# A change to a kernel

A Trainium2 kernel in raw Bass. Each change is traced through the code before it is run; then its result is given, and at the end why.

## The inputs

From the reference program:

~~~python
kernel_name = 'mk_audio_tower_d1_tok_aud1d1024_r4_bf751c'
~~~

The reference program's inputs, by name, type and shape:

~~~text
x: float32 [8, 120000]
L0_tok_W: float32 [256, 80]
L0_tok_b: float32 [256]
L0_tok_ln_gamma: float32 [256]
L0_tok_ln_beta: float32 [256]
L0_attn_Wq: float32 [256, 256]
L0_attn_bq: float32 [256]
L0_attn_Wk: float32 [256, 256]
L0_attn_bk: float32 [256]
L0_attn_Wv: float32 [256, 256]
L0_attn_bv: float32 [256]
L0_attn_Wo: float32 [256, 256]
L0_attn_bo: float32 [256]
L0_ffn_clip_x: float32 [1]
L0_ffn_clip_down: float32 [1]
L0_ffn_w_gate: float32 [704, 256]
L0_ffn_w_up: float32 [704, 256]
L0_ffn_w_down: float32 [256, 704]
~~~

## The kernel

This version passes the check below. Parts that the changes do not touch are left out, as marked.

~~~python
from contextlib import ExitStack
import concourse.bass as bass
from concourse import mybir
F32 = mybir.dt.float32
BF16 = mybir.dt.bfloat16
ALU = mybir.AluOpType
ACT = mybir.ActivationFunctionType
AX = mybir.AxisListType
B, RF, D, H, I = 8, 80, 256, 16, 704
L = 120000 // RF
DH = D // H
P = 128
KB = D // P
T = 125
NT = 4
CH = T * NT
NC = L // CH
NG = B * NC
# ... lines 19 to 33 left out
QBUF = 4
# ... lines 35 to 37 left out
IB = -(-I // P)
ROWS = [min(P, I - P * i) for i in range(IB)]
FULL = I // P
SLOTS = 1 + NOFF
GROUPS = -(-SLOTS // 2)
PARTS = 3
HALVES = (slice(0, 4), slice(4, GROUPS))
RESIDENT = 8
SPILLED = NG - RESIDENT
LN_EPS = 1e-5
QMAX = 127.0
MAGIC = 1.5 * 2.0 ** 23
def later(n):
    return not isinstance(n, int) or n > 0
# ... lines 52 to 61 left out
def audio_tower(nc, x, tok_w, tok_b, ln_g, ln_b, wq, bq, wk, bk, wv, bv, wo, bo,
                clip_x, clip_down, w_gate, w_up, w_down, out):
    h2_dram = nc.dram_tensor("h2_scratch", (B * L, D), F32).ap()
    hid_dram = nc.dram_tensor("hidden_scratch", (SPILLED * P, FULL * CH), F32).ap()
    tail_dram = nc.dram_tensor("hidden_tail_scratch", (SPILLED * ROWS[-1], CH), F32).ap()
    ctx = ExitStack()
    with ctx:
        def sb(name, shape, dt=F32, where=ctx):
            return where.enter_context(nc.sbuf_tensor(name, shape, dt))
        def sem(name):
# ... lines 72 to 87 stand in the diff
            return sb_(name, shape, dt, mem)
# ... lines 89 to 104 stand in the diff
        head_sum = sb("head_sum", [P, 2, 32])
        minus_half = sb("minus_half", [T, NT])
        x_in = sb("x_in", [T, NC, NT, RF])
# ... lines 108 to 126 left out
        qk = sb("qk", [P, QBUF, KB, CH])
        sc = sb("sc", [P, 2, CH])
# ... lines 129 to 136 left out
        w3T = sb("w3T", [2 * PARTS * H, GROUPS, NT, P], BF16)
        spread_sel = sb("spread_sel", [2 * PARTS * H, 2, KB, P], BF16)
# ... lines 139 to 148 stand in the diff
        s_load = sem("weights_loaded")
        s_const = sem("constants_made")
# ... lines 151 to 207 left out
        s_rst2 = sem("rstd_two_kept")
        s_xh2 = sem("h2_normed")
# ... lines 210 to 215 stand in the diff
            @block.sync
            def _(sp):
                for n, src in zip("qkvo", (wq, wk, wv, wo)):
                    sp.dma_start(raw_w[n][:, :, :], src.rearrange("(k p) c -> p k c", p=P)).then_inc(s_load, 16)
                sp.dma_start(raw_tok[:, :, :], tok_w.rearrange("(k p) c -> p k c", p=P)).then_inc(s_load, 16)
                sp.dma_start(tokT[RF:RF + 1, :], tok_b.rearrange("(a c) -> a c", a=1)).then_inc(s_load, 16)
                for dst, src in ((bias_qk[:, 0, :], bq), (bias_qk[:, 1, :], bk), (bias_v[:, :], bv)):
                    sp.dma_start(dst, src.rearrange("(k p) -> p k", p=P),
# ... lines 224 to 227 left out
                def load_x(b, c):
                    g = NC * b + c
                    if later(g - NC + 1):
                        sp.wait_ge(s_xtr, g - NC + 1)
                    src = x[bass.ds(g, 1), :].rearrange("a (t p r) -> p (a t) r", t=NT, p=T)
                    sp.dma_start(x_in[:, c, :, :], src).then_inc(s_x[c], 16)
                def store_h2(b, c, par):
                    g = NC * b + c
                    sp.wait_ge(s_h2, g + 1)
                    dst = h2_dram[bass.ds(g * CH, CH), :].rearrange("(t p) d -> p t d", p=T)
                    sp.dma_start(dst, h[:, par, NT * c:NT * c + NT, :]).then_inc(s_h2out[par][c], 16)
# ... lines 239 to 245 stand in the diff
                    for u in range(2):
                        b, par = 2 * i + (1 + u), 1 - u
                        loads(b + 1)
# ... lines 249 to 254 left out
                for par in range(2):
                    for c in range(NC):
                        sp.wait_ge(s_h2out[par][c], 16 * B // 2)
            @block.tensor
            def _(pe):
# ... lines 260 to 262 left out
                for i, n in enumerate("qkvo"):
                    if later(i - 1):
                        pe.wait_ge(s_wcp, i - 1)
                    bank = (pA, pS, pA, pS)[i]
                    for ob in range(KB):
                        for kb in range(KB):
                            mm = nc.tensor.transpose(bank[:, kb, ob * P:(ob + 1) * P],
                                                     raw_w[n][:, ob, kb * P:(kb + 1) * P], ident[:, :])
                    mm.then_inc(s_wtr, 1)
                for ob in range(KB):
                    mm = nc.tensor.transpose(pW[0:RF, 0, ob * P:(ob + 1) * P], raw_tok[:, ob, :], ident[:, :])
                mm.then_inc(s_wtr, 1)
                for o in range(KB):
                    for kb in range(KB):
                        mm = nc.tensor.matmul(pV[:, 0, 2 * o:2 * o + 2], permute[:, kb, o, :], bias_qk[:, :, kb],
                                              start=(kb == 0), stop=(kb == KB - 1))
                mm.then_inc(s_wtr, 1)
                pe.wait_ge(s_wcp, 6)
                def transpose_x(b, c, par):
                    g = NC * b + c
                    pe.wait_ge(s_x[c], 16 * (b + 1))
                    for t in range(NT):
                        mm = nc.tensor.transpose(pA[0:RF, 0, t * T:(t + 1) * T], x_in[:, c, t, :],
                                                 ident[0:T, 0:T])
                    mm.then_inc(s_xtr, 1)
                def tokenize(b, c, par):
                    g = NC * b + c
                    pe.wait_ge(s_xcp, g + 1)
                    for t in range(NT):
                        mm = nc.tensor.matmul(pA[0:T, t // 2, (t % 2) * D:(t % 2 + 1) * D],
# ... lines 293 to 295 left out
                def transpose_xn(b, c, par):
# ... lines 297 to 300 left out
                    for kb in range(KB):
                        for t in range(NT):
                            mm = nc.tensor.transpose(pA[:, kb, t * T:(t + 1) * T],
# ... lines 304 to 418 left out
                def output(b, c, par, tiles):
                    g = NC * b + c
                    pe.wait_ge(s_at, g + 1)
                    for t in tiles:
                        for kb in range(KB):
                            mm = nc.tensor.matmul(pV[0:T, t // 2, (t % 2) * D:(t % 2 + 1) * D],
                                                  attnT[:, kb, t * T:(t + 1) * T], wT["o"][:, kb, :],
                                                  start=(kb == 0), stop=(kb == KB - 1))
                    mm.then_inc(s_wo, 1)
                def slot(b, c, par):
# ... lines 429 to 449 left out
                    else:
                        transpose_scores(*now)
                        pe.wait_ge(s_diff, 1)
                        transpose_x(*coming)
# ... lines 454 to 460 stand in the diff
                        pe.wait_ge(s_kvq, 6 * (c - 1))
                    transpose_x(0, c, 0)
# ... lines 463 to 489 left out
            def _(act):
                for i, n in enumerate("qkvo"):
                    act.wait_ge(s_wtr, i + 1)
                    for kb in range(KB):
                        dst, src = wT[n][:, kb, :], (pA, pS, pA, pS)[i][:, kb, 0:D]
                        if n in "qk":
                            dst = dst.rearrange("p (o h d) -> p h o d", o=KB, h=H)
                            src = src.rearrange("p (h o d) -> p h o d", h=H, o=KB)
                        last = nc.scalar.activation(dst, src, ACT.Copy)
                    last.then_inc(s_wcp, 1)
                act.wait_ge(s_wtr, 5)
                act.wait_ge(s_load, 16 * NLOAD)
                nc.scalar.activation(tokT[0:RF, :], pW[0:RF, 0, 0:D], ACT.Copy).then_inc(s_wcp, 1)
# ... lines 503 to 514 left out
                def tokenize(b, c, par):
# ... lines 516 to 520 left out
                    for t in range(NT):
                        last = nc.scalar.activation(y[:, t, :], pA[0:T, t // 2, (t % 2) * D:(t % 2 + 1) * D],
# ... lines 523 to 622 left out
                def copy_attention(b, c, par):
# ... lines 624 to 627 left out
                    nc.scalar.activation(attnT[:, :, :], pV[:, :, 0:CH], ACT.Copy).then_inc(s_at, 1)
                def normalize_h2(b, c, par):
# ... lines 630 to 634 left out
                    for t in range(NT):
                        last = nc.scalar.activation(xh2[:, t, :], h[:, par, NT * c + t, :], ACT.Identity,
                                                    scale=rstd["two"][:, t:t + 1], bias=shift["two"][:, t:t + 1])
                    last.then_inc(s_xh2, 1)
                def slot(b, c, par, turn):
# ... lines 640 to 664 left out
                    split_weights(*now, 2)
                    if soon:
# ... lines 667 to 673 stand in the diff
                    if c:
                        copy_xn(0, c - 1, 0)
# ... lines 676 to 692 left out
                normalize_h2(*chunk(*end, -1))
                copy_attention(*end)
# ... lines 695 to 701 stand in the diff
                nc.vector.memset(vT[:, :, :, 0:PAD], 0.0).then_inc(s_zero, 1)
                dve.wait_ge(s_load, 16 * NLOAD)
                dve.wait_ge(s_zero, 2)
                def moments(n, g, src):
                    for t in range(NT):
                        last = nc.vector.bn_stats(stats[n][:, t, :], src(t))
                    last.then_inc(s_stat[n], 1)
# ... lines 709 to 718 left out
                    nc.vector.scalar_tensor_tensor(between[n][:, :], apart[n][:, :], 0.25, apart[n][:, :],
                                                   ALU.mult, ALU.mult).then_inc(s_mv[n], 1)
# ... lines 721 to 727 left out
                def scale_rows(b, c, par):
                    g = NC * b + c
                    def rows(v):
                        return v[:, :].unsqueeze(1).to_broadcast([T, NT, D])
                    dve.wait_ge(s_y, g + 1)
                    nc.vector.tensor_tensor(y[:, :, :], y[:, :, :], rows(gamma), ALU.mult).then_inc(s_yg, 1)
                    dve.wait_ge(s_yg, g + 1)
                    nc.vector.tensor_tensor(y[:, :, :], y[:, :, :], rows(beta), ALU.add).then_inc(s_yb, 1)
# ... lines 736 to 798 left out
                def residual(b, c, par):
# ... lines 800 to 802 left out
                    rows = h[:, par, NT * c:NT * c + NT, :]
                    nc.vector.tensor_tensor(rows, pV[0:T, :, :].rearrange("p a (t d) -> p (a t) d", t=2), rows,
                                            ALU.add).then_inc(s_h2, 1)
# ... lines 806 to 810 left out
                    nc.vector.tensor_copy(h2_negmean[:, bass.ds(NT * g, NT)], negmean["two"][:, :])
                def absmax(b, c, par):
                    g = NC * b + c
                    dve.wait_ge(s_pow["two"], g + 1)
                    nc.vector.tensor_copy(h2_rstd[:, bass.ds(NT * g, NT)], rstd["two"][:, :]).then_inc(s_rst2, 1)
                    dve.wait_ge(s_xh2, g + 1)
                    nc.vector.tensor_reduce(h2_absmax[:, bass.ds(g, 1)], xh2[:, :, :], AX.XY, ALU.max,
                                            apply_absolute_value=True).then_inc(s_amax, 1)
                def slot(b, c, par):
# ... lines 820 to 843 left out
                    if coming:
# ... lines 845 to 854 stand in the diff
                    for u in range(2):
# ... lines 856 to 869 left out
            def _(pool):
                nc.gpsimd.memset(ident[:, :], 0.0).then_inc(s_const, 1)
                nc.gpsimd.memset(head_sum[:, :, :], 1.0).then_inc(s_const, 1)
                nc.gpsimd.memset(permute[:, :, :, :], 0.0).then_inc(s_const, 1)
# ... lines 874 to 995 left out
                rstds("two", NG - 2)
# ... lines 997 to 1021 stand in the diff
        clip = sb("clip", [P, 2])
# ... lines 1023 to 1025 left out
        xmax_part = sb("xmax_part", [P, 1])
# ... lines 1027 to 1031 left out
        x_scale = sb("x_scale", [P, 1])
# ... lines 1033 to 1035 left out
        gate_scale = sb("gate_scale", [P, IB])
        up_scale = sb("up_scale", [P, IB])
        quant = sb("quant", [T, NG * NT])
        hid_max = sb("hid_max", [P, NG])
        h2 = sb("h2", [T, 2, NT, D])
        quant_shift = sb("quant_shift", [T, NG * NT])
        qb = sb("qb", [T, 2, NT])
# ... lines 1043 to 1048 stand in the diff
        res = sb("res", [T, 2, NT, D])
# ... lines 1050 to 1061 stand in the diff
        s_all = sem("global_max")
        s_h2 = [sem(f"h2_loaded_{n}") for n in range(2)]
# ... lines 1064 to 1070 stand in the diff
        s_g = sem("gate_product")
# ... lines 1072 to 1077 stand in the diff
        s_hc = sem("hidden_clipped")
        s_hi = sem("hidden_integer")
        s_dn = sem("down_product")
        s_os = sem("output_scaled")
        s_res = sem("output_ready")
# ... lines 1083 to 1090 stand in the diff
        def hid_of(g):
            return hid_dram[bass.ds(g * P, P), :].rearrange("p (i n) -> p i n", i=FULL)
        def tail_of(g):
            return tail_dram[bass.ds(g * ROWS[-1], ROWS[-1]), :]
        def first_pass(eng, body):
            for g in range(2):
                body(g, g, 0, g, NG - 1 - g)
# ... lines 1098 to 1105 left out
        def second_pass(eng, body):
# ... lines 1107 to 1111 left out
            with eng.Fori(RESIDENT // 2, NG // 2 - 1) as i:
                for u in range(2):
                    body(2 * i + u, u, i, 2 * i + (u - RESIDENT), u, 2)
            for n in range(NG - 2, NG):
                body(n, n % 2, n // 2, n - RESIDENT, n % 2, NG - 1 - n)
        def hid_at(place, rows=P, blocks=slice(0, IB)):
            at = place if isinstance(place, int) else bass.ds(place, 1)
            v = hid[0:rows, at, blocks, :]
            return v if isinstance(place, int) else v.rearrange("p a i n -> p (a i) n")
# ... lines 1121 to 1131 stand in the diff
                def load_h2(g, buf):
                    if later(g - 1):
# ... lines 1134 to 1140 stand in the diff
                    load_h2(g, g % 2)
                with sp.Fori(2, SPILLED // 2 + 2) as i:
# ... lines 1143 to 1145 left out
                for g in range(SPILLED + 4, NG):
                    load_h2(g, g % 2)
                def load_hidden(n, buf, g):
                    if later(n - RESIDENT - 1):
                        sp.wait_ge(s_hi, n - 1)
                    sp.dma_start(hid[:, buf, 0:FULL, :], hid_of(g)).then_inc(s_hld[buf], 16)
                    sp.dma_start(hid[0:ROWS[-1], buf, FULL, :], tail_of(g)).then_inc(s_hld[buf], 16)
                def load_h2_again(n, buf, g):
                    if later(n - 1):
                        sp.wait_ge(s_res, n - 1)
                    sp.dma_start(h2[:, buf, :, :], rows_of(g)).then_inc(s_h2b[buf], 16)
                def put(n, buf, g):
                    sp.wait_ge(s_res, n + 1)
# ... lines 1159 to 1164 stand in the diff
                    sp.wait_ge(s_hst[buf], 16 * SPILLED)
                    load_hidden(RESIDENT + buf, buf, buf)
                with sp.Fori(1, RESIDENT // 2) as i:
# ... lines 1168 to 1170 left out
                put(RESIDENT - 2, 0, NG - 2)
# ... lines 1172 to 1178 left out
                with sp.Fori(RESIDENT // 2 + 2, NG // 2) as i:
                    for u in range(2):
                        load_hidden(2 * i + u, u, 2 * i + (u - RESIDENT))
                        put(2 * i + (u - 3), 1 - u, 2 * i + (u - 3 - RESIDENT))
                        load_h2_again(2 * i + (u - 1), 1 - u, 2 * i + (u - 1 - RESIDENT))
                put(NG - 3, 1, NG - 3 - RESIDENT)
                load_h2_again(NG - 1, 1, NG - 1 - RESIDENT)
                for n in range(NG - 2, NG):
                    put(n, n % 2, n - RESIDENT)
                for buf in range(2):
# ... lines 1189 to 1220 stand in the diff
                        pe.wait_ge(s_xcp, g - 1)
                    for kb in range(KB):
                        for t in range(NT):
                            mm = nc.tensor.transpose(pT[buf][:, kb, t * P:t * P + T],
                                                     xi[:, buf, t, kb * P:(kb + 1) * P], ident16[0:T, 0:T])
                    mm.then_inc(s_xt, 1)
                def gate_up(g, buf, k, place, follow):
                    pe.wait_ge(s_xcp, g + 1)
                    for i in range(IB):
                        m = ROWS[i]
                        for bank, weights, used, done in ((pG, gateT, s_silu, s_g), (pU, upT, s_hid, s_u)):
                            if later(IB * g + i - 2):
                                pe.wait_ge(used, IB * g + i - 2)
                            for kb in range(KB):
                                mm = nc.tensor.matmul(bank[0:m, i % 3, 0:CH], weights[:, kb, i * P:i * P + m],
                                                      xiT[:, buf, kb, :], start=(kb == 0), stop=(kb == KB - 1))
                            mm.then_inc(done, 1)
# ... lines 1238 to 1241 left out
                pe.wait_ge(s_silu, IB * NG)
                pe.wait_ge(s_hid, IB * NG)
                def down(n, buf, k, g, place, follow):
# ... lines 1245 to 1247 left out
                    bank = (pG, pU)[buf]
                    for t in range(NT):
                        for i in range(IB):
                            m = ROWS[i]
                            mm = nc.tensor.matmul(bank[0:T, t // 2, (t % 2) * D:(t % 2 + 1) * D],
                                                  hi[0:m, buf, i, t * T:(t + 1) * T], downT[0:m, i, :],
                                                  start=(i == 0), stop=(i == IB - 1))
                    mm.then_inc(s_dn, 1)
# ... lines 1256 to 1276 stand in the diff
                    act.wait_ge(s_h2[buf], 16 * (k + 1))
                    act.wait_ge(s_pick, g + 1)
                    if later(g - 1):
                        act.wait_ge(s_xi, g - 1)
                    for t in range(NT):
                        last = nc.scalar.activation(xs[:, buf, t, :], h2[:, buf, t, :], ACT.Identity,
                                                    scale=qs[:, buf, t:t + 1], bias=qb[:, buf, t:t + 1])
                    last.then_inc(s_xs, 1)
                def copy_x(g, buf):
                    act.wait_ge(s_xt, g + 1)
                    if later(IB * (g - 1)):
                        act.wait_ge(s_u, IB * (g - 1))
                    nc.scalar.activation(xiT[:, buf, :, :].rearrange("p k (t n) -> p k t n", t=NT),
                                         pT[buf][:, :, :].rearrange("p k (t n) -> p k t n", t=NT)[:, :, :, 0:T],
                                         ACT.Copy).then_inc(s_xcp, 1)
                def silus(g, buf, k, place, follow):
                    for i in range(IB):
                        m = ROWS[i]
                        act.wait_ge(s_g, IB * g + i + 1)
                        if later(IB * g + i - 1):
                            act.wait_ge(s_hid, IB * g + i - 1)
                        nc.scalar.activation(silu[0:m, i % 2, :], pG[0:m, i % 3, 0:CH], ACT.Silu,
                                             scale=gate_scale[0:m, i:i + 1]).then_inc(s_silu, 1)
# ... lines 1300 to 1308 left out
                def scale(n, buf, k, g, place, follow):
                    if isinstance(place, int) and place < 2:
                        act.wait_ge(s_hld[buf], 32 * (k + (1 - RESIDENT // 2)))
                    v = hid_at(place)
                    nc.scalar.activation(v, v, ACT.Copy, scale=h_inv[:, :], bias=MAGIC).then_inc(s_hx, 1)
                act.wait_ge(s_hmax, NG)
                second_pass(act, scale)
            @block.vector
            def _(dve):
                step = [0]
                def link(ins):
# ... lines 1320 to 1350 stand in the diff
                                            ).then_inc(s_sc, 1)
                    dve.wait_ge(s_sc, seen + 1)
                    nc.vector.tensor_scalar(s[:, :], s0[:, :], 1.0 / QMAX, None, ALU.mult).then_inc(s_sc, 1)
                    dve.wait_ge(s_sc, seen + 2)
                    nc.vector.reciprocal(inv[:, :], s[:, :]).then_inc(s_sc, 1)
# ... lines 1356 to 1364 stand in the diff
                nc.vector.tensor_tensor(quant_shift[:, :], h2_negmean[:, :], quant[:, :], ALU.mult).then_inc(s_sc, 1)
                def round_x(g, buf):
# ... lines 1367 to 1369 left out
                    nc.vector.tensor_scalar(xi[:, buf, :, :], xs[:, buf, :, :], MAGIC, MAGIC, ALU.add, ALU.subtract
                                            ).then_inc(s_xi, 1)
                def hidden(g, buf, k, place, follow):
                    if isinstance(place, int) and place < 2 and later(k):
                        dve.wait_ge(s_hst[buf], 32 * k)
                    for i in range(IB):
                        m = ROWS[i]
                        dve.wait_ge(s_u, IB * g + i + 1)
                        dve.wait_ge(s_silu, IB * g + i + 1)
                        nc.vector.scalar_tensor_tensor(hid_at(place, m, slice(i, i + 1))[:, 0, :] if not isinstance(place, int)
                                                       else hid[0:m, place, i, :], pU[0:m, i % 3, 0:CH],
                                                       up_scale[0:m, i:i + 1], silu[0:m, i % 2, :],
                                                       ALU.mult, ALU.mult).then_inc(s_hid, 1)
                    if follow >= 2:
                        round_x(g + 2, buf)
                    dve.wait_ge(s_hid, IB * (g + 1))
                    nc.vector.tensor_reduce(hid_max[:, bass.ds(g, 1)], hid_at(place), AX.XY, ALU.max,
# ... lines 1387 to 1392 stand in the diff
                scale(hmax_part, hmax, 1, hs0, h_scale, h_inv, SCALES)
                nc.vector.tensor_scalar(out_scale[:, :], down_scale[:, :], h_scale[0:T, :], None, ALU.mult
                                        ).then_inc(s_sc, SCALES - 3)
                dve.wait_ge(s_sc, 2 * SCALES)
                def to_integers(n, buf, place):
# ... lines 1398 to 1404 left out
                    nc.vector.tensor_scalar(hi[:, buf, :, :], v, MAGIC, None, ALU.subtract).then_inc(s_hi, 1)
                def finish(n, buf, k):
                    bank = (pG, pU)[buf]
# ... lines 1408 to 1410 left out
                    for a in range(2):
                        last = nc.vector.tensor_tensor(res[:, buf, 2 * a:2 * a + 2, :],
                                                       bank[0:T, a, :].rearrange("p (t d) -> p t d", t=2),
                                                       out_scale[:, :].unsqueeze(1).to_broadcast([T, 2, D]), ALU.mult)
                    last.then_inc(s_os, 1)
# ... lines 1416 to 1421 left out
                        finish(n - 1, 1 - buf, k - 1 + buf)
                second_pass(dve, output)
# ... lines 1424 to 1429 stand in the diff
                pool.wait_ge(s_sc, SCALES)
                def pick(g, buf):
# ... lines 1432 to 1445 left out
                def add(n, buf, k, g, place, follow):
# ... lines 1447 to 1470 left out
~~~

## The check

Each version is built for the chip and then run in the instruction-level simulator with its race detector on. The run must end, and the outputs must be finite and agree with the reference within bounds. A version can fail by a data race, a semaphore race, a deadlock, NaN or inf, wrong values, a read of memory that it has not written, or a refusal by the build. The simulator fills memory that was never written with NaN and refuses most reads of bytes that still belong to an earlier tile. The race detector takes semaphore waits and drains, with what follows from them, as order. Queue order serves between TensorE's matmuls and transposes, except in the row-tile case below; on another engine it does not order a compute instruction's write after an earlier compute instruction's read, whatever the distance. It also counts as data races, when nothing orders them, two engines on one PSUM bank and 32-partition quadrant, reads included; two matmuls from different row tiles of one tiling mode into one bank and quadrant; and two Pool instructions in which different Q7 cores both read or both write the same 16 partitions, the cores being counted from each operand's start partition. A wait on an engine's compute instruction covers its earlier compute instructions. Most reads of SBUF or PSUM bytes last written under another tensor's name are refused, padding included.

## Change 1, to the kernel above

~~~diff
--- before.py
+++ after.py
@@ -72,16 +72,17 @@
             return ctx.enter_context(nc.semaphore(name))
         ident = sb("ident", [P, P])
         ident16 = sb("ident16", [P, P], BF16)
-        ones = sb("ones", [P, P])
         h2_negmean = sb("h2_negmean", [T, NG * NT])
         h2_rstd = sb("h2_rstd", [T, NG * NT])
         h2_absmax = sb("h2_absmax", [T, NG])
-        attention_phase(nc, ctx, sb, sem, ident, ident16, ones, h2_negmean, h2_rstd, h2_absmax, h2_dram,
-                        x, tok_w, tok_b, ln_g, ln_b, wq, bq, wk, bk, wv, bv, wo, bo)
-        ffn_phase(nc, ctx, sb, sem, ident, ident16, ones, h2_negmean, h2_rstd, h2_absmax, h2_dram,
-                  hid_dram, tail_dram, clip_x, clip_down, w_gate, w_up, w_down, out)
-def attention_phase(nc, ctx, sb_, sem, ident, ident16, ones, h2_negmean, h2_rstd, h2_absmax, h2_dram,
-                    x, tok_w, tok_b, ln_g, ln_b, wq, bq, wk, bk, wv, bv, wo, bo):
+        ffn_w = {"g": sb("gateT", [P, KB, I], BF16), "u": sb("upT", [P, KB, I], BF16), "d": sb("downT", [P, IB, D], BF16)}
+        ffn_scale = {"g": sb("scale_g", [P, IB]), "u": sb("scale_u", [P, IB]), "d": sb("scale_d", [P, KB])}
+        attention_phase(nc, ctx, sb, sem, ident, ident16, h2_negmean, h2_rstd, h2_absmax, h2_dram,
+                        ffn_w, ffn_scale, w_gate, w_up, w_down, x, tok_w, tok_b, ln_g, ln_b, wq, bq, wk, bk, wv, bv, wo, bo)
+        ffn_phase(nc, ctx, sb, sem, ident, ident16, h2_negmean, h2_rstd, h2_absmax, h2_dram,
+                  hid_dram, tail_dram, ffn_w, ffn_scale, clip_x, clip_down, out)
+def attention_phase(nc, ctx, sb_, sem, ident, ident16, h2_negmean, h2_rstd, h2_absmax, h2_dram,
+                    ffn_w, ffn_scale, w_gate, w_up, w_down, x, tok_w, tok_b, ln_g, ln_b, wq, bq, wk, bk, wv, bv, wo, bo):
     mem = ExitStack()
     with mem:
         def sb(name, shape, dt=F32):
@@ -89,16 +90,16 @@
         wvp = sb("wvp", [P, VBUF, 2, KB, CH])
         raw_w = {n: wvp[:, 0, :, :, :].rearrange("p a k n -> p (a k n)")[:, i * KB * D:(i + 1) * KB * D]
                  .rearrange("p (k d) -> p k d", k=KB) for i, n in enumerate("qkvo"[:3])}
-        raw_w["o"] = wvp[:, 1, :, :, :].rearrange("p a k n -> p (a k n)")[:, 0:KB * D].rearrange(
-            "p (k d) -> p k d", k=KB)
+        spare = wvp[:, 1, :, :, :].rearrange("p a k n -> p (a k n)")
+        raw_w["o"] = spare[:, 0:KB * D].rearrange("p (k d) -> p k d", k=KB)
+        permute = spare[:, KB * D:KB * D + KB * KB * P].rearrange("p (k o c) -> p k o c", k=KB, o=KB)
+        raw_tok = spare[:, KB * D + KB * KB * P:KB * D + KB * KB * P + KB * RF].rearrange("p (k r) -> p k r", k=KB)
         wT = {n: sb(f"w{n}T", [P, KB, D]) for n in "qkvo"}
-        raw_tok = sb("raw_tok", [P, KB, RF])
         tokT = sb("tokT", [RF + 1, D])
         bias_qk = sb("bias_qk", [P, 2, KB])
         bias_v = sb("bias_v", [P, KB])
         bias_k = sb("bias_k", [P, KB])
         bias_q = sb("bias_q", [P, KB])
-        permute = sb("permute", [P, KB, KB, P])
         gamma = sb("gamma", [T, D])
         beta = sb("beta", [T, D])
         bo_row = sb("bo_row", [T, D])
@@ -139,10 +140,21 @@
         wv0 = sb("wv0", [P, KB, CH])
         attnT = sb("attnT", [P, KB, CH])
         xh2 = sb("xh2", [T, NT, D])
+        spare = qk[:, :, :, :].rearrange("p a k n -> p (a k n)")
+        ffn_raw = {"g": spare[:, 0:IB * D].rearrange("p (i c) -> p i c", i=IB),
+                   "u": spare[:, IB * D:2 * IB * D].rearrange("p (i c) -> p i c", i=IB),
+                   "d": wvp[:, 2, :, :, :].rearrange("p a k n -> p (a k n)")[:, 0:KB * I]
+                   .rearrange("p (k c) -> p k c", k=KB)}
+        ffn_int = {n: v[:, :, :].rearrange("p k n -> p (k n)").bitcast(BF16)[:, 0:rows * cols]
+                   .rearrange("p (i c) -> p i c", i=rows)
+                   for n, v, rows, cols in (("g", sc, IB, D), ("u", attnT, IB, D), ("d", wv0, KB, I))}
+        ffn_max = {"g": sb("gate_max", [P, IB]), "u": sb("up_max", [P, IB]), "d": sb("down_max", [P, KB])}
+        ffn_inv = {n: sb(f"inverse_{n}", [P, v.shape[1]]) for n, v in ffn_max.items()}
         pA = mem.enter_context(nc.psum_tensor("pA", [P, 2, BANK], F32))
         pS = mem.enter_context(nc.psum_tensor("pS", [P, 2, BANK], F32))
         pW = mem.enter_context(nc.psum_tensor("pW", [P, 2, BANK], F32))
         pV = mem.enter_context(nc.psum_tensor("pV", [P, 2, BANK], F32))
+        ffn_pT = [bank[:, :, :].bitcast(BF16) for bank in (pS, pW)]
         p3T = [bank[:, :, :].bitcast(BF16).rearrange("p a (s t n) -> p (a s) t n", s=2, t=NT) for bank in (pW, pV)]
         banks = (pS, pW)
         pT = pA[:, :, :].rearrange("p a (t c) -> p (a t) c", t=2)
@@ -210,6 +222,11 @@
         s_amax = sem("h2_absmax_kept")
         s_h2out = [[sem(f"h2_stored_{par}_{c}") for c in range(NC)] for par in range(2)]
         s_zero = sem("pads_zeroed")
+        s_ffnl = sem("ffn_weights_loaded")
+        s_step = sem("ffn_weight_step")
+        s_int = sem("ffn_weights_quantized")
+        s_tr = sem("ffn_weights_transposed")
+        s_cp = sem("ffn_weights_copied")
         NLOAD = 4 + 1 + 1 + 3 + 3
         CONSTS = 6
         with nc.Block() as block:
@@ -239,7 +256,14 @@
                 def loads(b):
                     for c in range(NC):
                         load_x(b, c)
-                loads(0)
+                load_x(0, 0)
+                for n, src in (("g", w_gate), ("u", w_up)):
+                    sp.dma_start(ffn_raw[n][:, 0:FULL, :], src[0:FULL * P, :].rearrange("(i p) c -> p i c", p=P)
+                                 ).then_inc(s_ffnl, 16)
+                    sp.dma_start(ffn_raw[n][0:ROWS[-1], FULL, :], src[FULL * P:I, :]).then_inc(s_ffnl, 16)
+                sp.dma_start(ffn_raw["d"][:, :, :], w_down.rearrange("(k p) c -> p k c", p=P)).then_inc(s_ffnl, 16)
+                for c in range(1, NC):
+                    load_x(0, c)
                 loads(1)
                 store_h2(0, 0, 0)
                 with sp.Fori(0, (B - 2) // 2) as i:
@@ -454,7 +478,29 @@
                         tokenize(*coming)
                         for ob in range(KB):
                             queries(now, soon, coming, ob)
+                def transpose_ffn(names):
+                    for name, first in names:
+                        for i in range(IB):
+                            n = first + i
+                            if later(n - 1):
+                                pe.wait_ge(s_cp, n - 1)
+                            m = ROWS[i]
+                            for kb in range(KB):
+                                if name == "d":
+                                    mm = nc.tensor.transpose(ffn_pT[n % 2][0:m, 0, kb * P:(kb + 1) * P],
+                                                             ffn_int[name][:, kb, i * P:i * P + m], ident16[:, :])
+                                else:
+                                    mm = nc.tensor.transpose(ffn_pT[n % 2][:, kb, 0:m],
+                                                             ffn_int[name][0:m, i, kb * P:(kb + 1) * P],
+                                                             ident16[0:m, 0:m])
+                            mm.then_inc(s_tr, 1)
                 for c in range(NC):
+                    if c == 1:
+                        pe.wait_ge(s_int, 2)
+                        transpose_ffn((("g", 0), ("u", IB)))
+                    if c == 2:
+                        pe.wait_ge(s_int, 3)
+                        transpose_ffn((("d", 2 * IB),))
                     if c:
                         pe.wait_ge(s_y, c)
                     if c > 1:
@@ -667,7 +713,23 @@
                         project_q(*soon)
                     if coming:
                         normalize(*coming)
+                def copy_ffn(names):
+                    for name, first in names:
+                        for i in range(IB):
+                            n = first + i
+                            m = ROWS[i]
+                            act.wait_ge(s_tr, n + 1)
+                            if name == "d":
+                                last = nc.scalar.activation(ffn_w[name][0:m, i, :], ffn_pT[n % 2][0:m, 0, 0:D], ACT.Copy)
+                            else:
+                                last = nc.scalar.activation(ffn_w[name][:, :, i * P:i * P + m],
+                                                            ffn_pT[n % 2][:, :, 0:m], ACT.Copy)
+                            last.then_inc(s_cp, 1)
                 for c in range(NC):
+                    if c == 1:
+                        copy_ffn((("g", 0), ("u", IB)))
+                    if c == 2:
+                        copy_ffn((("d", 2 * IB),))
                     copy_x(0, c, 0)
                     tokenize(0, c, 0)
                     gelu(0, c, 0, 0)
@@ -695,7 +757,6 @@
                 normalize_h2(*end)
             @block.vector
             def _(dve):
-                nc.vector.memset(ones[:, :], 1.0)
                 nc.vector.memset(xT[64:96, :], 1.0)
                 nc.vector.memset(minus_half[:, :], -0.5).then_inc(s_zero, 1)
                 nc.vector.memset(kT[:, :, :, 0:PAD], 0.0)
@@ -845,10 +906,34 @@
                         normalize(*coming)
                     if c == 0:
                         sum_values(b, par)
+                step = [0]
+                def link(ins):
+                    step[0] += 1
+                    ins.then_inc(s_step, 1)
+                    dve.wait_ge(s_step, step[0])
+                def quantize_ffn(n):
+                    raw = ffn_raw[n]
+                    link(nc.vector.tensor_reduce(ffn_max[n][:, :], raw[:, :, :], AX.X, ALU.max,
+                                                 apply_absolute_value=True))
+                    link(nc.vector.tensor_scalar(ffn_scale[n][:, :], ffn_max[n][:, :], 1.0 / QMAX, None, ALU.mult))
+                    link(nc.vector.reciprocal(ffn_inv[n][:, :], ffn_scale[n][:, :]))
+                    for i in range(ffn_max[n].shape[1]):
+                        ins = nc.vector.tensor_scalar(raw[:, i, :], raw[:, i, :], ffn_inv[n][:, i:i + 1], QMAX,
+                                                      ALU.mult, ALU.min)
+                    link(ins)
+                    link(nc.vector.tensor_scalar(raw[:, :, :], raw[:, :, :], -QMAX - 1.0, MAGIC, ALU.max, ALU.add))
+                    nc.vector.tensor_scalar(ffn_int[n][:, :, :], raw[:, :, :], MAGIC, None, ALU.subtract
+                                            ).then_inc(s_int, 1)
+                for n in "gu":
+                    link(nc.vector.memset(ffn_raw[n][ROWS[-1]:P, FULL, :], 1.0))
+                dve.wait_ge(s_ffnl, 16 * 5)
+                quantize_ffn("g")
                 for c in range(NC):
                     tokenize(0, c, 0)
                     scale_rows(0, c, 0)
                     normalize(0, c, 0)
+                    if c < 2:
+                        quantize_ffn("ud"[c])
                 for c in range(NC):
                     slot(0, c, 0)
                 with dve.Fori(0, (B - 2) // 2) as i:
@@ -997,25 +1082,14 @@
                 for k in range(REACH[-1] // 2):
                     add_values(*end, k)
                 rstds("two", NG - 1)
-def ffn_phase(nc, ctx, sb_, sem, ident, ident16, ones, h2_negmean, h2_rstd, h2_absmax, h2_dram,
-              hid_dram, tail_dram, clip_x, clip_down, w_gate, w_up, w_down, out):
+def ffn_phase(nc, ctx, sb_, sem, ident, ident16, h2_negmean, h2_rstd, h2_absmax, h2_dram,
+              hid_dram, tail_dram, ffn_w, ffn_scale, clip_x, clip_down, out):
     mem = ExitStack()
     with mem:
         def sb(name, shape, dt=F32):
             return sb_(name, shape, dt, mem)
-        hid = sb("hid", [P, 2 + RESIDENT, IB, CH])
-        spare = [hid[:, 2 + RESIDENT - n, :, :].rearrange("p i n -> p (i n)") for n in (1, 2)]
-        raw = {"g": spare[0][:, 0:IB * D].rearrange("p (i c) -> p i c", i=IB),
-               "u": spare[1][:, 0:IB * D].rearrange("p (i c) -> p i c", i=IB),
-               "d": spare[0][:, IB * D:IB * D + KB * I].rearrange("p (k c) -> p k c", k=KB)}
-        ints = {"g": sb("int_gate", [P, IB, D], BF16), "u": sb("int_up", [P, IB, D], BF16),
-                "d": sb("int_down", [P, KB, I], BF16)}
-        gateT = sb("gateT", [P, KB, I], BF16)
-        upT = sb("upT", [P, KB, I], BF16)
-        downT = sb("downT", [P, IB, D], BF16)
-        wmax = {"g": sb("gate_max", [P, IB]), "u": sb("up_max", [P, IB]), "d": sb("down_max", [P, KB])}
-        wscale = {n: sb(f"scale_{n}", [P, v.shape[1]]) for n, v in wmax.items()}
-        winv = {n: sb(f"inverse_{n}", [P, v.shape[1]]) for n, v in wmax.items()}
+        gateT, upT, downT = (ffn_w[n] for n in "gud")
+        ones = sb("ones", [P, T])
         diag = sb("diag", [P, KB, P])
         down_scale = sb("down_scale", [T, D])
         out_scale = sb("out_scale", [T, D])
@@ -1043,6 +1117,7 @@
         qs = sb("qs", [T, 2, NT])
         xs = sb("xs", [T, 2, NT, D])
         xi = sb("xi", [T, 2, NT, D], BF16)
+        hid = sb("hid", [P, 2 + RESIDENT, IB, CH])
         xiT = sb("xiT", [P, 2, KB, CH], BF16)
         silu = sb("silu", [P, 2, CH])
         hi = sb("hi", [P, 2, IB, CH], BF16)
@@ -1050,12 +1125,10 @@
         pT = [mem.enter_context(nc.psum_tensor(f"pT{i}", [P, KB, BANK], BF16)) for i in range(2)]
         pG = mem.enter_context(nc.psum_tensor("pG", [P, 3, BANK], F32))
         pU = mem.enter_context(nc.psum_tensor("pU", [P, 3, BANK], F32))
-        s_wl = sem("ffn_weights_loaded")
-        s_wm = sem("weight_step")
-        s_int = sem("ffn_weights_quantized")
-        s_zero = sem("ffn_zeroed")
-        s_tr = sem("ffn_weights_transposed")
-        s_cp = sem("ffn_weights_copied")
+        s_wl = sem("clips_loaded")
+        s_wm = sem("clip_step")
+        s_tr = sem("down_scale_spread")
+        s_cp = sem("down_scale_copied")
         s_sig = sem("exp_of_clip")
         s_sc = sem("scale_step")
         s_part = sem("partition_max")
@@ -1064,7 +1137,6 @@
         s_pick = sem("row_scales_picked")
         s_xs = sem("x_scaled")
         s_xc = sem("x_clipped")
-        s_xr = sem("x_rounded")
         s_xi = sem("x_integer")
         s_xt = sem("x_transposed_ffn")
         s_xcp = sem("x_copied_ffn")
@@ -1072,6 +1144,7 @@
         s_u = sem("up_product")
         s_silu = sem("silu_ready")
         s_hid = sem("hidden_ready")
+        s_none = sem("missing_channels_zeroed")
         s_hmax = sem("hidden_max_kept")
         s_hst = [sem(f"hidden_stored_{n}") for n in range(2)]
         s_hld = [sem(f"hidden_loaded_{n}") for n in range(2)]
@@ -1083,8 +1156,6 @@
         s_out = [sem(f"output_stored_{n}") for n in range(2)]
         s_h2b = [sem(f"h2_loaded_again_{n}") for n in range(2)]
         s_hx = sem("hidden_scaled")
-        DIAG = 2 + 3 * 5 + 1
-        NTR = 3 * IB
         SCALES = 7
         def rows_of(g):
             return h2_dram[bass.ds(g * CH, CH), :].rearrange("(t p) d -> p t d", p=T)
@@ -1121,11 +1192,6 @@
         with nc.Block() as block:
             @block.sync
             def _(sp):
-                for n, src in (("g", w_gate), ("u", w_up)):
-                    sp.dma_start(raw[n][:, 0:FULL, :], src[0:FULL * P, :].rearrange("(i p) c -> p i c", p=P)
-                                 ).then_inc(s_wl, 16)
-                    sp.dma_start(raw[n][0:ROWS[-1], FULL, :], src[FULL * P:I, :]).then_inc(s_wl, 16)
-                sp.dma_start(raw["d"][:, :, :], w_down.rearrange("(k p) c -> p k c", p=P)).then_inc(s_wl, 16)
                 for n, src in enumerate((clip_x, clip_down)):
                     sp.dma_start(clip[:, n:n + 1], src.rearrange("(a c) -> a c", a=1).to_broadcast([P, 1])
                                  ).then_inc(s_wl, 16)
@@ -1134,7 +1200,7 @@
                         sp.wait_ge(s_xs, g - 1)
                     sp.dma_start(h2[:, buf, :, :], rows_of(g)).then_inc(s_h2[buf], 16)
                 def store_hidden(g, buf):
-                    sp.wait_ge(s_hmax, g + 1)
+                    sp.wait_ge(s_hid, IB * (g + 1))
                     sp.dma_start(hid_of(g), hid[:, buf, 0:FULL, :]).then_inc(s_hst[buf], 16)
                     sp.dma_start(tail_of(g), hid[0:ROWS[-1], buf, FULL, :]).then_inc(s_hst[buf], 16)
                 for g in range(4):
@@ -1159,6 +1225,7 @@
                     dst = out[bass.ds(g * CH, CH), :].rearrange("(t p) d -> p t d", p=T)
                     sp.dma_start(dst, res[:, buf, :, :]).then_inc(s_out[buf], 16)
                 sp.wait_ge(s_xs, NG)
+                sp.wait_ge(s_hmax, NG)
                 for n in range(2):
                     load_h2_again(n, n, SPILLED + n)
                 for buf in range(2):
@@ -1189,32 +1256,12 @@
                     sp.wait_ge(s_out[buf], 8 * NG)
             @block.tensor
             def _(pe):
-                pe.wait_ge(s_int, 3)
-                n = 0
-                for name in "gu":
-                    for i in range(IB):
-                        if later(n - 1):
-                            pe.wait_ge(s_cp, n - 1)
-                        for kb in range(KB):
-                            mm = nc.tensor.transpose(pT[n % 2][:, kb, 0:ROWS[i]],
-                                                     ints[name][0:ROWS[i], i, kb * P:(kb + 1) * P],
-                                                     ident16[0:ROWS[i], 0:ROWS[i]])
-                        mm.then_inc(s_tr, 1)
-                        n += 1
-                for i in range(IB):
-                    if later(n - 1):
-                        pe.wait_ge(s_cp, n - 1)
-                    for kb in range(KB):
-                        mm = nc.tensor.transpose(pT[n % 2][0:ROWS[i], 0, kb * P:(kb + 1) * P],
-                                                 ints["d"][:, kb, i * P:i * P + ROWS[i]], ident16[:, :])
-                    mm.then_inc(s_tr, 1)
-                    n += 1
-                pe.wait_ge(s_wm, DIAG)
+                pe.wait_ge(s_wm, 2)
                 for kb in range(KB):
-                    mm = nc.tensor.matmul(pG[0:T, 0, kb * P:(kb + 1) * P], ones[:, 0:T], diag[:, kb, :],
+                    mm = nc.tensor.matmul(pG[0:T, 0, kb * P:(kb + 1) * P], ones[:, :], diag[:, kb, :],
                                           start=True, stop=True)
                 mm.then_inc(s_tr, 1)
-                pe.wait_ge(s_cp, NTR + 1)
+                pe.wait_ge(s_cp, 1)
                 def transpose_x(g, buf):
                     pe.wait_ge(s_xi, g + 1)
                     if later(g - 1):
@@ -1256,21 +1303,9 @@
                 second_pass(pe, down)
             @block.scalar
             def _(act):
-                act.wait_ge(s_wl, 16 * 7)
+                act.wait_ge(s_wl, 16 * 2)
                 nc.scalar.activation(sig[:, :], clip[:, :], ACT.Exp, scale=-1.0).then_inc(s_sig, 1)
-                n = 0
-                for dst in (gateT, upT):
-                    for i in range(IB):
-                        act.wait_ge(s_tr, n + 1)
-                        nc.scalar.activation(dst[:, :, i * P:i * P + ROWS[i]], pT[n % 2][:, :, 0:ROWS[i]],
-                                             ACT.Copy).then_inc(s_cp, 1)
-                        n += 1
-                for i in range(IB):
-                    act.wait_ge(s_tr, n + 1)
-                    nc.scalar.activation(downT[0:ROWS[i], i, :], pT[n % 2][0:ROWS[i], 0, 0:D], ACT.Copy
-                                         ).then_inc(s_cp, 1)
-                    n += 1
-                act.wait_ge(s_tr, n + 1)
+                act.wait_ge(s_tr, 1)
                 nc.scalar.activation(down_scale[:, :], pG[0:T, 0, 0:D], ACT.Copy).then_inc(s_cp, 1)
                 act.wait_ge(s_sc, SCALES)
                 def normalize(g, buf, k):
@@ -1320,31 +1355,15 @@
                     step[0] += 1
                     ins.then_inc(s_wm, 1)
                     dve.wait_ge(s_wm, step[0])
-                dve.wait_ge(s_wl, 16 * 7)
-                nc.vector.memset(xmax_part[:, :], 0.0)
-                for n in "gu":
-                    link(nc.vector.memset(raw[n][ROWS[-1]:P, FULL, :], 1.0))
-                for n in "gud":
-                    link(nc.vector.tensor_reduce(wmax[n][:, :], raw[n][:, :, :], AX.X, ALU.max,
-                                                 apply_absolute_value=True))
-                    link(nc.vector.tensor_scalar(wscale[n][:, :], wmax[n][:, :], 1.0 / QMAX, None, ALU.mult))
-                    link(nc.vector.reciprocal(winv[n][:, :], wscale[n][:, :]))
-                    for i in range(wmax[n].shape[1]):
-                        ins = nc.vector.tensor_scalar(raw[n][:, i, :], raw[n][:, i, :], winv[n][:, i:i + 1], QMAX,
-                                                      ALU.mult, ALU.min)
-                    link(ins)
-                    link(nc.vector.tensor_scalar(raw[n][:, :, :], raw[n][:, :, :], -QMAX - 1.0, MAGIC,
-                                                 ALU.max, ALU.add))
-                    nc.vector.tensor_scalar(ints[n][:, :, :], raw[n][:, :, :], MAGIC, None,
-                                            ALU.subtract).then_inc(s_int, 1)
+                link(nc.vector.memset(ones[:, :], 1.0))
                 for kb in range(KB):
-                    ins = nc.vector.tensor_scalar(diag[:, kb, :], ident[:, :], wscale["d"][:, kb:kb + 1], None, ALU.mult)
+                    ins = nc.vector.tensor_scalar(diag[:, kb, :], ident[:, :], ffn_scale["d"][:, kb:kb + 1], None,
+                                                  ALU.mult)
                 link(ins)
-                assert step[0] == DIAG
-                nc.vector.memset(hid[ROWS[-1]:P, :, FULL, :], 0.0)
                 dve.wait_ge(s_sig, 1)
                 link(nc.vector.tensor_scalar(sig1[:, :], sig[:, :], 1.0, None, ALU.add))
                 link(nc.vector.reciprocal(clip_sig[:, :], sig1[:, :]))
+                link(nc.vector.memset(xmax_part[:, :], 0.0))
                 def scale(part, everywhere, k, s0, s, inv, seen):
                     dve.wait_ge(s_all, k + 1)
                     nc.vector.tensor_scalar(s0[:, :], everywhere[:, :], clip_sig[:, k:k + 1], None, ALU.mult
@@ -1356,9 +1375,9 @@
                     dve.wait_ge(s_sc, seen + 3)
                 nc.vector.tensor_reduce(xmax_part[0:T, :], h2_absmax[:, :], AX.X, ALU.max).then_inc(s_part, 1)
                 scale(xmax_part, xmax, 0, xs0, x_scale, x_inv, 0)
-                nc.vector.tensor_scalar(gate_scale[:, :], wscale["g"][:, :], x_scale[:, :], None, ALU.mult
+                nc.vector.tensor_scalar(gate_scale[:, :], ffn_scale["g"][:, :], x_scale[:, :], None, ALU.mult
                                         ).then_inc(s_sc, 1)
-                nc.vector.tensor_scalar(up_scale[:, :], wscale["u"][:, :], x_scale[:, :], None, ALU.mult
+                nc.vector.tensor_scalar(up_scale[:, :], ffn_scale["u"][:, :], x_scale[:, :], None, ALU.mult
                                         ).then_inc(s_sc, 1)
                 nc.vector.tensor_scalar(quant[:, :], h2_rstd[:, :], x_inv[0:T, :], None, ALU.mult).then_inc(s_sc, 1)
                 dve.wait_ge(s_sc, SCALES - 1)
@@ -1387,6 +1406,7 @@
                                             apply_absolute_value=True).then_inc(s_hmax, 1)
                 round_x(0, 0)
                 round_x(1, 1)
+                dve.wait_ge(s_none, 1)
                 first_pass(dve, hidden)
                 dve.wait_ge(s_hmax, NG)
                 nc.vector.tensor_reduce(hmax_part[:, :], hid_max[:, :], AX.X, ALU.max).then_inc(s_part, 1)
@@ -1424,6 +1444,8 @@
                 finish(NG - 1, 1, NG // 2 - 1)
             @block.gpsimd
             def _(pool):
+                nc.gpsimd.memset(hid[ROWS[-1]:P, :, FULL, :], 0.0).then_inc(s_none, 1)
+                pool.wait_ge(s_none, 1)
                 pool.wait_ge(s_part, 1)
                 nc.gpsimd.partition_all_reduce(xmax[:, :], xmax_part[:, :], P, bass.bass_isa.ReduceOp.max
                                                ).then_inc(s_all, 1)
~~~

### Trace

1. Hunks in order:
- `ones` leaves the shared set. `ffn_w` (2816 + 2816 + 3072 bytes a partition) and `ffn_scale` join it, and the signatures change.
- `permute` and `raw_tok` become views of `wvp[:, 1]`.
- `ffn_raw` are views of `qk` and `wvp[:, 2]`; `ffn_int` are bf16 views of `sc`, `attnT`, `wv0`; `ffn_pT` are bf16 views of `pS`, `pW`.
- Semaphores `s_ffnl`, `s_step`, `s_int`, `s_tr`, `s_cp` are added to attention.
- Weight loads, transposes, copies and quantizing move into the attention prologue.
- The feed-forward phase loses that work, and `s_wl` and `s_wm` shrink. `ones` becomes [P, T], and `hid` is allocated later.
- `store_hidden` waits on `s_hid` and no longer on `s_hmax`. SP gains `s_hmax >= NG`. Pool zeroes the tail of `hid` under `s_none`.

2. Shapes. NC = 1500/500 = 3, NG = 24, IB = 6, `ROWS[-1]` = 64, FULL = 5. One `wvp` buffer holds 2·2·500 = 2000 floats: `raw_w["o"]` 0:512, `permute` 512:1024, `raw_tok` 1024:1184. `raw["d"]` needs 1408 of 2000. `qk` holds 4000 floats: "g" 0:1536, "u" 1536:3072. `sc` and `attnT` give 2000 bf16 for 1536; `wv0` gives 2000 for 1408. All fit. VBUF is on a line left out, so whether index 2 exists is not shown.

3. Do the `permute` and `raw_tok` bytes meet a later writer too soon? Their readers on PE precede `pe.wait_ge(s_wcp, 6)`, and `raw_w["o"]` was already in buffer 1 under the same protection. Weighted values can be written only after scores, hence after those PE reads. The view order `(k o c)` matches the indexing `permute[:, kb, o, :]`.

4. Prologue loads. DVE fills `ffn_raw[n][64:128, 5, :]`, while DMA fills rows 0:64 of that block and blocks 0:5. These are disjoint. `dve.wait_ge(s_ffnl, 16 * 5)` takes all five DMAs, the full total. SP reaches them after `load_x(0, 0)`, whose `later(g - NC + 1)` is false, so nothing blocks.

5. `quantize_ffn`: each `link` waits for the running step, 2 after the memsets and 7 after "g". The per-row operations write disjoint rows, and the wait on the last covers the earlier ones. The last instruction increments `s_int`. The order is g before the loop, u after chunk 0, d after chunk 1, giving 1, 2, 3, matching PE's waits 2 and 3.

6. Deadlock? PE at c = 1 waits for `s_int` 2. DVE needs `tokenize`, `scale_rows` and `normalize` of chunk 0, fed by PE and ACT work of c = 0. ACT at c = 1 waits in `copy_ffn` for PE, with its c = 0 work already issued. At c = 2 PE waits for `s_int` 3; DVE needs chunk 1's gelu, which ACT issues at c = 1 without PE's c = 2 work. No cycle appears in the printed lines.

7. Can `qk`, `sc`, `attnT`, `wv0` or `wvp[:, 2]` be overwritten while they hold weights? ACT calls `copy_xn(0, c - 1, 0)` at iteration c, so chunk 0's projections come in PE's c = 1 trip, behind `s_int` 2 and the g/u transposes. Products into `qk` and scores into `sc` need those. `attnT`, `wv0` and `wvp[:, 2]` need softmax weights from PE's slots, after the prologue. PE's d transposes are issued before them. The reads are therefore ordered first through PE. The Pool lines are left out.

8. PSUM at c = 1. `pS` last held setup transposes and `pW` the token weights; ACT's reads are covered by `s_wcp` 6. Transpose n waits for `s_cp >= n - 1`, so n = 2 waits for copy 0 before reusing `pS`. The bf16 output matches the bf16 input. Nothing accumulates, and the Trainium skill's PSUM page says a 1- or 2-byte transpose overwrites and never adds.

9. PSUM at c = 2. The d transposes stand before `pe.wait_ge(s_kvq, 6 * (c - 1))`. n = 12 needs only `s_cp` 11 and n = 13 only 12, both met in the c = 1 trip. Could chunk 0's projections still be unread in `pS` or `pW`? `s_int` 3 does not close this: DVE needs gelu of chunk 1, which ACT issues before `copy_xn(0, 0, 0)`. The projection lines are left out. What is printed is that the `s_kvq` wait stands directly before `transpose_x`, which writes `pA`; `copy_xn` alone would free `pA` from the transposed rows, so the wait fits projections that land in `pA`. This remains the open risk.

10. Leaving the trips: after transposes 10, 11 or 16, 17, PE runs `tokenize`, which waits `s_xcp >= g + 1`. ACT issues `copy_x(0, c, 0)` after `copy_ffn`, so all weight copies from `pS` and `pW` are finished before scores use these banks.

11. Space: attention gains about 8704 + 56 + 112 bytes and loses 512 + 640 + 2048, about 5.7 KB net. The total cannot be formed. The later phase loses 8960 bytes of integers.

12. Feed-forward waits. DVE's removed `s_wl` wait guarded raw weights; `clip` is read by ACT after `16 * 2`, and DVE takes `s_sig`. `ones` is step 1 and `diag` step 2, matching `pe.wait_ge(s_wm, 2)`. `s_tr` and `s_cp` each reach 1. `xmax_part` is zeroed under `link` before its rows 0:T are reduced. The matmul reads [P, 125] of `ones`, all written.

13. `store_hidden` on `s_hid`: g = 0 waits for 6, which covers every written block. But `s_hst` no longer implies the reduce of g finished, and hidden(g + 2) overwrites its slot on DVE. Is that write-after-read open? hidden(g + 1) executes `dve.wait_ge(s_hid, IB * (g + 2))`, on DVE instructions issued after that reduce, and such a wait covers earlier ones. For g = 0 this is 12, before trip 2 writes. The reloads from SP are held by the new `sp.wait_ge(s_hmax, NG)`.

14. Tail of `hid`: Pool writes partitions 64:128 of block 5 in all ten slots; DVE waits `s_none` before the first reduce. DVE's first-pass writes and the DMA writes there touch rows 0:64 only. ACT's whole-slot scaling follows `s_hmax` NG. Pool's memset is legal in SBUF.

15. Weighing: no printed line shows a certain fault. The riskiest new access is the d transpose into `pS`/`pW` before the `s_kvq` wait, which would be a data race if projections used those banks; the placement of that wait before writes of `pA` points away from it. The most tempting WAR, on `hid`, closes with `dve.wait_ge(s_hid, IB * (g + 1))`. The forecast is a pass.

Verdict before the run: it passes the check (chance of passing: 73 in 100).

### Result

The version passed the check.

## Why change 1 passed

A near version failed with a data race:

~~~text
RaceCondition: Serialization hazard (Pool instruction with Q7 core 0 writing SBUF partitions 64-79 then Pool instruction with Q7 core 4 writing SBUF partitions 64-79): the earlier instruction is Pool instruction #628 and engine Pool is only synchronized with Pool instructions through #627 when the current instruction issues; two Q7 cores both reading, or both writing, the same 16 SBUF partitions at the same time can corrupt data and hang the Pool engine (seen on trn2 hardware). Make the Pool engine wait for the earlier instruction's completion before it issues the current one.
Earlier instruction:
[cut]
~~~

From that version to this one:

~~~diff
--- before.py
+++ after.py
@@ -1446,4 +1446,5 @@
             def _(pool):
                 nc.gpsimd.memset(hid[ROWS[-1]:P, :, FULL, :], 0.0).then_inc(s_none, 1)
+                pool.wait_ge(s_none, 1)
                 pool.wait_ge(s_part, 1)
                 nc.gpsimd.partition_all_reduce(xmax[:, :], xmax_part[:, :], P, bass.bass_isa.ReduceOp.max
~~~

The change moves the zeroing of the missing channels to the Pool engine: `nc.gpsimd.memset(hid[ROWS[-1]:P, :, FULL, :], 0.0)`. This operand starts at partition 64, and the cores are counted from there, so core 0 writes partitions 64-79. The next Pool instruction, `partition_all_reduce` into `xmax[:, :]`, spans all partitions, so core 4 serves 64-79.

The rule comes from the check and the message: two Pool instructions in which different cores both write the same 16 partitions need the earlier one's completion. Different tensors do not help.

The line that closes it is `pool.wait_ge(s_none, 1)` directly after the memset. The near version differs by that line alone. Its message names a Pool instruction with core 0 writing partitions 64-79, then one with core 4 writing the same, unsynchronized. The instruction listing is cut, but the added wait takes only the memset's semaphore and stands before the all-reduce, and the cores named are those of these two, so they are the memset and the all-reduce.

`pool.wait_ge(s_part, 1)` does not serve: DVE increments `s_part` before it waits for `s_none`, so `s_part` says nothing about the memset. In the kernel before, the zeroing stood on DVE (`nc.vector.memset(hid[ROWS[-1]:P, ...`), so no such Pool pair arose.

On a chip. No chip run of this version is shown, and a pass in the simulator leaves that open.

The trace in hindsight. The forecast was right, but the place where the near version broke was missed. Step 14 closed the Pool memset with "Pool's memset is legal in SBUF" and DVE's `s_none` wait; it never compared its cores with those of the all-reduce, nor mentioned `pool.wait_ge(s_none, 1)`.

Step 15 is false in "The riskiest new access is the d transpose": the demonstrated one is the Pool memset at start partition 64.

Step 13's order for `hid` holds: 12 for g = 0 recounts correctly. Steps 2, 7, 9 and 11 rested on left-out lines (VBUF, projections, Pool code, total space); the pass settles those doubts for the checker.

To carry over. When a memset moves to Pool with an operand that starts at a partition other than 0, count its Q7 cores from that start and check for a completion wait or an explicit drain before the next Pool instruction that also writes the same partitions with other cores.
